# Loading of the last image pair: completion tracking for its two transfers, and the waits that use it

A Trainium2 kernel in raw Bass, reviewed for correctness before it was run.

## The reference

~~~python
import numpy as np
import jax
import jax.numpy as jnp
def _softmax(x, axis=-1):
    return jax.nn.softmax(x, axis=axis)
def _gelu(x):
    return jax.nn.gelu(x, approximate=True)
def _silu(x):
    return jax.nn.silu(x)
def _sigmoid(x):
    return jax.nn.sigmoid(x)
def _layernorm(x, axis=-1, eps=1e-5):
    m = jnp.mean(x, axis=axis, keepdims=True)
    v = jnp.var(x, axis=axis, keepdims=True)
    return (x - m) / jnp.sqrt(v + eps)
def _scatter_add(tgt, idx, src, axis=0):
    return tgt.at[idx].add(src)
def _segment_sum(src, seg, n):
    return jax.ops.segment_sum(src, seg, n)
kernel_name = 'mk_conv_preact_d1_conv_nchw32_a35970'
def setup_inputs(seed: int = 0):
    np.random.seed(seed)
    _w = jnp.asarray
    def _rec_inputs():
        import jax
        import jax.numpy as jnp
        _gk = jax.random.key(seed)
        x = -0.0002928 + 1 * jax.random.normal(jax.random.fold_in(_gk, 1), (8, 32, 128, 128), jnp.float32)
        return x
    x = _rec_inputs()
    def _L0_conv_setup():
        import jax, jax.numpy as jnp
        import numpy as np
        key = jax.random.key(seed)
        k1, k2, k3 = jax.random.split(key, 3)
        x = jax.random.normal(k1, (8, 32, 128, 128), dtype=jnp.float32)
        weight = jax.random.normal(k2, (32, 32, 3, 3), dtype=jnp.float32)
        bias = jax.random.normal(k3, (32,), dtype=jnp.float32)
        return {'x': x, 'weight': weight, 'bias': bias, 'stride': 1, 'padding': 1}
    _L0_conv_all = _L0_conv_setup()
    _L0_conv_in = {k: v for k, v in _L0_conv_all.items() if k in ('weight', 'bias', )}
    del _L0_conv_all
    return {
        "x": x,
        "L0_conv_weight": _L0_conv_in["weight"],
        "L0_conv_bias": _L0_conv_in["bias"],
    }
def reference(x, L0_conv_weight, L0_conv_bias):
    import jax
    import jax.numpy as jnp
    def _L0_conv_ref(x, weight, bias, stride, padding):
        import jax, jax.numpy as jnp
        import numpy as np
        B, C, H, W = x.shape
        O, _, K, _ = weight.shape
        fft_H = 2 ** int(np.ceil(np.log2(H + K - 1)))
        fft_W = 2 ** int(np.ceil(np.log2(W + K - 1)))
        px = jnp.pad(x, ((0, 0), (0, 0), (0, fft_H - H), (0, fft_W - W)))
        fx = jnp.fft.fft2(px, norm='ortho')
        pw = jnp.pad(weight, ((0, 0), (0, 0), (0, fft_H - K), (0, fft_W - K)))
        wf = jnp.fft.fft2(pw, norm='ortho')
        fout = jnp.einsum('bihw,oihw->bohw', fx, wf)
        sp = jnp.fft.ifft2(fout, norm='ortho').real
        out_h = (H + 2 * padding - K) // stride + 1
        out_w = (W + 2 * padding - K) // stride + 1
        sh = (fft_H - out_h) // 2
        sw = (fft_W - out_w) // 2
        out = sp[:, :, sh:sh + out_h, sw:sw + out_w]
        return out + bias[None, :, None, None]
    def _gn(v, G=16, eps=1e-5):
        B_, C_, H_, W_ = v.shape
        g = v.reshape(B_, G, C_ // G, H_, W_)
        m = jnp.mean(g, axis=(2, 3, 4), keepdims=True)
        s = jnp.var(g, axis=(2, 3, 4), keepdims=True)
        return ((g - m) / jnp.sqrt(s + eps)).reshape(v.shape)
    def _ln_c(v, eps=1e-6):
        m = jnp.mean(v, axis=1, keepdims=True)
        s = jnp.var(v, axis=1, keepdims=True)
        return (v - m) / jnp.sqrt(s + eps)
    def _ln_t(v, eps=1e-5):
        m = jnp.mean(v, axis=-1, keepdims=True)
        s = jnp.var(v, axis=-1, keepdims=True)
        return (v - m) / jnp.sqrt(s + eps)
    def _to_tokens(v):
        B_, C_, H_, W_ = v.shape
        return v.reshape(B_, C_, H_ * W_).transpose(0, 2, 1)
    def _from_tokens(t, like):
        B_, C_, H_, W_ = like.shape
        return t.transpose(0, 2, 1).reshape(B_, C_, H_, W_)
    x = x + _L0_conv_ref(_gn(x), L0_conv_weight, L0_conv_bias, 1, 1)
    return x
~~~

## The kernel before

This version passed the check below.

~~~python
import concourse.bass as bass
from concourse import mybir
F32 = mybir.dt.float32
AF = mybir.ActivationFunctionType
ALU = mybir.AluOpType
P = 128
EPS = 1e-5
FFT = 256
FILL = 8
BANK = 512
LANDED = 16
class Queues:
    def __init__(self, nc):
        self.nc = nc
        self.names = {"pe": nc.tensor, "dve": nc.vector, "act": nc.scalar, "pool": nc.gpsimd, "sp": nc.sync}
        self.sems = {}
        self.done = {}
        self.seen = {name: {} for name in self.names}
        self.kept = None
        for name in self.names:
            if name != "sp":
                self.sems[name] = nc.alloc_semaphore(f"done_{name}")
                self.done[name] = 0
    def semaphore(self, name):
        self.sems[name] = self.nc.alloc_semaphore(name)
        self.done[name] = 0
    def _learn(self, name, token):
        for of, value in token.items():
            self.seen[name][of] = max(self.seen[name].get(of, 0), value)
    def __call__(self, name, emit, *needs, mark=False, adds=None):
        engine, seen = self.names[name], self.seen[name]
        if name == "pe" and self.kept is not None:
            self.kept.append((emit, [(of, token[of]) for token, of in needs if seen.get(of, 0) < token[of]], mark))
            for token, of in needs:
                self._learn(name, token)
            if not mark:
                return None
            self.done[name] += 1
            return {**seen, name: self.done[name]}, name
        waits = {}
        for token, of in needs:
            if seen.get(of, 0) < token[of]:
                waits[of] = max(waits.get(of, 0), token[of])
        for token, of in needs:
            self._learn(name, token)
        waits = list(waits.items())
        for of, value in waits[:-1]:
            engine.wait_ge(self.sems[of], value)
        op = emit(engine)
        if waits:
            of, value = waits[-1]
            op.wait_op(self.sems[of], value, "sem-ge")
        if adds is not None:
            of, by = adds, LANDED
        elif mark:
            of, by = name, int(mark)
        else:
            return None
        op.then_inc(self.sems[of], by)
        self.done[of] += by
        return {**seen, of: self.done[of]}, of
    @staticmethod
    def ahead(token, by):
        token, of = token
        return {**token, of: token[of] - by}, of
    def emit_loop(self, times, steps):
        kept, self.kept = self.kept, None
        size = len(kept) // times
        assert size * times == len(kept)
        rounds = [kept[k * size : (k + 1) * size] for k in range(times)]
        seen, plan = {}, []
        for place in range(size):
            waits = {}
            for k in range(times):
                assert rounds[k][place][2] == rounds[0][place][2]
                for of, value in rounds[k][place][1]:
                    value -= k * steps[of]
                    if value > seen.get(of, 0):
                        seen[of] = waits[of] = value
            plan.append(waits)
        for waits in plan:
            for of, value in waits.items():
                assert 0 < value and value + (times - 1) * steps[of] <= self.done[of], (of, value)
        engine = self.names["pe"]
        values, at = {}, {}
        for of in steps:
            first = next(plan[place][of] for place in range(size) if of in plan[place])
            values[of] = engine.alloc_register(f"value_{of}")
            at[of] = first
            engine.reg_mov(values[of], at[of])
        begin = dict(at)
        with engine.Fori(0, times):
            for place in range(size):
                emit, _, mark = rounds[0][place]
                for of, value in plan[place].items():
                    if value != at[of]:
                        engine.reg_add(values[of], values[of], value - at[of])
                        at[of] = value
                    engine.wait_ge(self.sems[of], values[of])
                op = emit(engine)
                if mark:
                    op.then_inc(self.sems["pe"], 1)
            for of in steps:
                engine.reg_add(values[of], values[of], begin[of] + steps[of] - at[of])
def conv_preact_kernel(nc: bass.Bass, x: bass.AP, wb: bass.AP, out: bass.AP):
    NPAIR, _, _, H, W = x.shape
    B = 2 * NPAIR
    C = P // 4
    LO = (FFT - 2 * H) // 4 - 1
    N = H - LO
    ROWS = 11
    NCHUNK = N // ROWS
    REST = 6
    MOST = 126
    LAST = 24
    def sbuf(name, *shape):
        return nc.alloc_sbuf_tensor(name, list(shape), F32).ap()
    def psum(name, *shape):
        return nc.alloc_psum_tensor(name, list(shape), F32).ap()
    put = Queues(nc)
    pairs = [sbuf(f"x{pair}", P, 2, H, W) for pair in range(NPAIR)]
    xts = [pairs[img // 2][:, img % 2] for img in range(B)]
    wb_sb = sbuf("wb_sb", *wb.shape)
    loaded = {}
    def load(to, of, *needs, by="sp"):
        name = f"load{len(put.sems)}"
        put.semaphore(name)
        return put(by, lambda e: e.dma_start(to, of), *needs, adds=name)
    weights_in = load(wb_sb, wb, by="act")
    eps = sbuf("eps", P, 1)
    eps_ok = put("pool", lambda e: e.memset(eps, EPS * FFT * FFT), mark=True)
    loaded[0] = []
    for half in range(2):
        rows = slice(half * H // 2, (half + 1) * H // 2)
        loaded[0].append((rows.stop, load(xts[0][:, rows, :], x[0, :, 0, rows, :], eps_ok)))
    for img in range(1, 4):
        loaded[img] = [(H, load(xts[img], x[img // 2, :, img % 2]))]
    loaded[4] = loaded[5] = [(H, load(pairs[2], x[2]))]
    whole, begun = pairs[3].rearrange("p b h w -> p (b h w)"), (2 * H - LAST) * W
    source = x[3].rearrange("p b h w -> p (b h w)")
    begin = load(whole[:, :begun], source[:, :begun])
    loaded[6] = [(H, begin)]
    loaded[7] = [(H - LAST, begin), (H, load(whole[:, begun:], source[:, begun:]))]
    def rows_in(img, last):
        return [token for k, (_, token) in enumerate(loaded[img]) if k == 0 or loaded[img][k - 1][0] < last]
    NUMBERS = 8 * H * W
    pair = sbuf("pair", P, P // 2, 2)
    w_sb = sbuf("w_sb", P, 4 * P)
    half = sbuf("half", P, 2 * C)
    avg = sbuf("avg", P, P)
    warm = sbuf("warm", P, 1)
    idle = sbuf("idle", P, 1)
    bias_sb = sbuf("bias_sb", P, 1)
    turn = sbuf("turn", 6, 2, 4)[:, :, 0:2]
    pair_ok = put("pool", lambda e: e.memset(pair, 1.0 / NUMBERS), mark=True)
    for step, base in ((-1, 0), (1, 1)):
        pair_ok = put(
            "pool",
            lambda e: e.affine_select(
                out=pair, in_=pair, pattern=[[2 * step, P // 2], [0, 2]], base=base,
                channel_multiplier=-step, compare_op=ALU.is_ge, fill=0.0,
            ),
            pair_ok, mark=True,
        )
    pair2 = pair.rearrange("p a b -> p (a b)")
    pair_ok = put(
        "pool", lambda e: e.tensor_add(half, pair2[:, 0 : 2 * C], pair2[:, 2 * C : 4 * C]), pair_ok, mark=True
    )
    avg_ok = put(
        "pool",
        lambda e: e.tensor_add(
            avg.rearrange("p (q c) -> p q c", q=4), *(
                half[:, k * C : (k + 1) * C].unsqueeze(1).to_broadcast([P, 4, C]) for k in range(2)
            )
        ),
        pair_ok, mark=True,
    )
    put("act", lambda e: e.activation(warm, eps, AF.Sqrt), eps_ok)
    gs = [sbuf(f"g{k}", P, N, N) for k in range(2)]
    first_sums = sbuf("first_sums", P, 2, 2)
    sums = [sbuf(f"sums{k}", P, 3) for k in range(2)]
    unused = sbuf("unused", P, H * W)
    origins = [sbuf(f"origin{img}", P, 1) for img in range(B)]
    squares = [sbuf(f"square{img}", P, 1) for img in range(B)]
    variances = [sbuf(f"var{img}", P, 1) for img in range(B)]
    stds = [sbuf(f"std{img}", P, 1) for img in range(B)]
    rstds = [sbuf(f"rstd{img}", P, 2) for img in range(B)]
    pss = [psum(f"ps{k}", P, NCHUNK, BANK) for k in range(2)]
    ps_ms = psum("ps_m", P, BANK)
    ps_w = psum("ps_w", P, BANK)
    first_ok, pilot_ok, origin_ok, sums_ok, group_ok, means_read = {}, {}, {}, {}, {}, {}
    normal, conv_ok, biased, added = {}, {}, {}, {}
    def take_first(img, *needs):
        first_ok[img] = put(
            "pool", lambda e: e.tensor_copy(sums[(img - 1) % 2][:, 2:3], xts[img][:, 0, 0:1]),
            *rows_in(img, 1), *needs, *([group_ok[img - 3]] if img > 3 else []), mark=True,
        )
    def pilot(img):
        pilot_ok[img] = put(
            "pe", lambda e: e.matmul(ps_w[:, img : img + 1], avg, xts[img][:, 0, 0:1], start=True, stop=True),
            *rows_in(img, 1), avg_ok, mark=True,
        )
    def to_sum(img, part):
        return first_sums[:, part, :] if img == 0 else sums[img % 2]
    def parts(img):
        return [slice(0, H // 2), slice(H // 2, H)] if img == 0 else [slice(0, H)]
    def sum_up(img):
        sums_ok.setdefault(img, [])
        for k, rows in enumerate(parts(img)):
            piece = xts[img][:, rows, :].rearrange("p h w -> p (h w)")
            sums_ok[img].append(
                put(
                    "dve",
                    lambda e: e.tensor_reduce(to_sum(img, k)[:, 0:1], piece, mybir.AxisListType.X, ALU.add),
                    *rows_in(img, rows.stop), *([group_ok[img - 2]] if img > 1 else []), mark=True,
                )
            )
    def pilot_back(img):
        of = ps_w[:, img : img + 1] if img < 2 else ps_ms[:, 2:3]
        origin_ok[img] = put(
            "act",
            lambda e: e.activation(origins[img], of, AF.Identity, scale=-float(NUMBERS // 8)),
            pilot_ok[img] if img < 2 else group_ok[img - 1], mark=True,
        )
    def sum_squares(img):
        sums_ok.setdefault(img, [])
        for k, rows in enumerate(parts(img)):
            piece = xts[img][:, rows, :].rearrange("p h w -> p (h w)")
            sums_ok[img].append(
                put(
                    "act",
                    lambda e: e.activation(
                        unused[:, rows.start * W : rows.stop * W], piece, AF.Square, bias=origins[img],
                        accum_out=to_sum(img, k)[:, 1:2],
                    ),
                    origin_ok[img], *rows_in(img, rows.stop), *([group_ok[img - 2]] if img > 1 else []), mark=True,
                )
            )
    def group(img, part=0):
        last = len(parts(img)) - 1
        of = to_sum(img, part)
        ok = put(
            "pe",
            lambda e: e.matmul(
                ps_ms[:, 0 : of.shape[1]], avg, of, start=(part == 0), stop=(part == last)
            ),
            *(sums_ok[img][part :: last + 1]), *([first_ok[img + 1]] if img and img + 1 < B else []),
            avg_ok, *means_read.get(img - 1, ()), mark=part == last,
        )
        if part == last:
            group_ok[img] = ok
    def take_std(img):
        square_ok = put(
            "act",
            lambda e: e.activation(squares[img], ps_ms[:, 0:1], AF.Square, bias=origins[img]),
            group_ok[img], origin_ok[img], mark=True,
        )
        var_ok = put(
            "dve",
            lambda e: e.tensor_scalar(variances[img], ps_ms[:, 1:2], squares[img], None, op0=ALU.subtract),
            square_ok, mark=True,
        )
        std_ok = put(
            "act",
            lambda e: e.activation(stds[img], variances[img], AF.Sqrt, bias=eps, scale=float(FFT * FFT)),
            var_ok, mark=True,
        )
        rstd_ok = put("dve", lambda e: e.reciprocal(rstds[img][:, 0:1], stds[img]), std_ok, mark=True)
        shift_ok = put(
            "dve",
            lambda e: e.tensor_scalar(
                rstds[img][:, 1:2], ps_ms[:, 0:1], rstds[img][:, 0:1], -1.0, op0=ALU.mult, op1=ALU.mult
            ),
            rstd_ok, mark=True,
        )
        means_read[img] = (shift_ok,)
    def normalize(img):
        xt, g, rstd = xts[img], gs[img % 2], rstds[img]
        normal[img] = []
        if img + 1 == B:
            ok = put(
                "act",
                lambda e: e.activation(
                    g, xt[:, LO:H, LO:W], AF.Identity, bias=rstd[:, 1:2], scale=rstd[:, 0:1]
                ),
                *means_read[img], *rows_in(img, H), *conv_ok.get(img - 2, ()), mark=3,
            )
            normal[img] = [put.ahead(ok, 2), put.ahead(ok, 1)]
            sums_ok[B] = [ok, put("dve", lambda e: e.tensor_copy(idle, eps), eps_ok, mark=True)]
            return
        for rows in (slice(0, ROWS + 1), slice(ROWS + 1, N)) if img == 0 else (slice(0, N),):
            ok = put(
                "act",
                lambda e: e.activation(
                    g[:, rows, :], xt[:, LO + rows.start : LO + rows.stop, LO:W], AF.Identity,
                    bias=rstd[:, 1:2], scale=rstd[:, 0:1],
                ),
                *means_read[img], *rows_in(img, H), *conv_ok.get(img - 2, ()), mark=rows.start == 0,
            )
            if ok:
                normal[img].append(ok)
        pilot_back(img + 1)
        normal[img].append(origin_ok[img + 1])
    def add_bias(*imgs):
        xt = pairs[imgs[0] // 2] if len(imgs) == 2 else xts[imgs[0]].unsqueeze(1)
        low = xt[:, :, N:H, :].rearrange("p b h w -> p b (h w)")
        right = xt[:, :, 0:N, N:W]
        free = [token for img in imgs for token in (*normal[img], *sums_ok[img])]
        free += [bias_ok] + ([warm_ok] if 0 in imgs else [])
        marks = (len(imgs) == 2 or imgs[0] >= B - 2, True)
        tokens = [
            put("pool", lambda e: e.tensor_scalar(part, part, 1.0, bias_sb, op0=ALU.mult, op1=ALU.add), *free, mark=mark)
            for part, mark in zip((low, right), marks)
        ]
        for img in imgs:
            biased[img] = [token for token in tokens if token]
    def multiply(img, n, products=range(4)):
        g = gs[img % 2]
        ps = pss[img % 2][:, n, 0 : ROWS * N].rearrange("p (r w) -> p r w", w=N)
        for k in products:
            dr, dc = k // 2, k % 2
            rows = min(ROWS, N - dr - n * ROWS)
            top = n * ROWS + dr
            needs = [normal[img][min(n, 1)]] + added.get(img - 2, [])
            ok = put(
                "pe",
                lambda e, k=k, dc=dc, rows=rows, top=top: e.matmul(
                    ps[:, 0:rows, 0 : N - dc], w_sb[:, k * P : (k + 1) * P],
                    g[:, top : top + rows, dc:N],
                    start=(k == 0), stop=(k == 3),
                ),
                *needs, mark=k == 3,
            )
        if ok:
            conv_ok[img] = [ok]
    def add(img, first, last):
        part = xts[img][:, first * ROWS : last * ROWS, 0:N].rearrange("p (n r) w -> p n r w", r=ROWS)
        ps = pss[img % 2][:, first:last, 0 : ROWS * N].rearrange("p n (r w) -> p n r w", w=N)
        ok = put(
            "dve",
            lambda e: e.scalar_tensor_tensor(part, in0=ps, scalar=bias_sb, in1=part, op0=ALU.add, op1=ALU.add),
            *conv_ok[img], bias_ok, mark=True,
        )
        added.setdefault(img, []).append(ok)
    put.semaphore("stored")
    put.semaphore("moved")
    def store(to, of, *needs, by="sp"):
        return put(by, lambda e: e.dma_start(to, of), *needs, adds="moved" if by == "pool" else "stored")
    def finished(*imgs):
        return [token for img in imgs for token in (*biased[img], *added[img])]
    def keep_warm(first, times, *needs):
        piece = xts[0][:, first : first + FILL, :].rearrange("p h w -> p (h w)")
        for _ in range(times):
            ok = put(
                "pe", lambda e: e.matmul(pss[1][:, 0, :], avg, piece, start=True, stop=True),
                *rows_in(0, first + FILL), *needs, mark=True,
            )
        return ok
    pilot(0)
    pilot_back(0)
    sum_up(0)
    sum_squares(0)
    keep_warm(0, 2)
    group(0, 0)
    taps = wb_sb[:, 0 : 15 * C].rearrange("p (a b o) -> p a b o", a=5, b=3)
    w5 = w_sb.rearrange("p (dr dc r k) -> p dr dc r k", dr=2, dc=2, r=2)
    places = {
        0: ((0, slice(0, 1), slice(2, 3)), (1, slice(0, 2), slice(0, 2))),
        1: ((0, slice(0, 2), slice(1, 3)), (1, slice(1, 2), slice(0, 1))),
    }
    w_zero = put("pool", lambda e: e.memset(w_sb, 0.0), mark=True)
    for q in range(4):
        rin, cin = q // 2, q % 2
        to = slice(q * C, (q + 1) * C)
        bias_ok = put("pool", lambda e: e.tensor_copy(bias_sb[to, :], wb_sb[:, 15 * C : 15 * C + 1]), weights_in, mark=True)
        for dc, c, b in places[cin]:
            w_ok = put(
                "pool",
                lambda e: e.tensor_copy(
                    w5[to, :, dc, :, c.start * C : c.stop * C],
                    taps[:, 1 - rin : 5 - rin, b, :].rearrange("p (dr r) b o -> p dr r (b o)", dr=2),
                ),
                w_zero, weights_in, mark=True,
            )
    group(0, 1)
    warm_ok = keep_warm(0, 1, w_ok)
    pilot(1)
    take_std(0)
    normalize(0)
    take_first(2, w_ok)
    turned = put(
        "pool", lambda e: e.dma_start(turn, wb[0:6, 0 : 2 * C].rearrange("p (a b) -> p a b", a=2)[:, :, 0:2]),
        adds="moved",
    )
    sum_squares(1)
    sum_up(1)
    for img in range(B):
        more = img + 1 < B
        put.kept = []
    for img in range(B):
        multiply(img, 0)
        multiply(img, 1, range(3))
        if img:
            add(img - 1, 0, NCHUNK)
            if img == 2 or img == 4:
                late = [begin] if img == 2 else []
                store(out[img // 2 - 1], pairs[img // 2 - 1], *late, *finished(img - 2, img - 1))
            elif img > 4:
                store(out[(img - 1) // 2, :, (img - 1) % 2], xts[img - 1], *finished(img - 1))
        group(img + 1)
        multiply(img, 1, range(3, 4))
        if img + 1 < B:
            take_std(img + 1)
            normalize(img + 1)
            if img < B - 4:
                take_first(img + 3)
            if img == B - 5:
                take_first(img + 4)
            if img in (0, 2):
                add_bias(img, img + 1)
            elif img > 2:
                add_bias(img + 1)
        multiply(img, 2)
        if img + 2 < B:
            sum_squares(img + 2)
            sum_up(img + 2)
    xt, to = xts[B - 1], out[NPAIR - 1, :, 1]
    last = xt[:, H - REST : H, :].rearrange("p h w -> p (h w)")
    rest = to[:, H - REST : H, :].rearrange("p h w -> p (h w)")
    most = rest[0:MOST, :].rearrange("(b a) n -> a b n", b=3)
    moved = store(most, last[0:MOST, :], biased[B - 1][0], turned, by="pool")
    store(to[:, N : H - REST, :], xt[:, N : H - REST, :], biased[B - 1][0])
    store(rest[MOST:P, :], last[MOST:P, :], biased[B - 1][0])
    add(B - 1, 0, 2)
    add(B - 1, 2, NCHUNK)
    stored = store(to[:, 0:N, :], xt[:, 0:N, :], biased[B - 1][1], *added[B - 1])
    put.emit_loop(NPAIR, {"act": 2 * 5, "dve": 2 * 5, "pool": 2 * 2})
    number = put.sems["moved"].num
    closed = put("pool", lambda e: e.dma_reset(range(number, number + 1)), moved, mark=True)
    put("sp", lambda e: e.wait_ge(put.sems["pool"], closed[0]["pool"]))
    seen = {**put.seen["sp"], "moved": put.done["moved"], "pool": put.done["pool"]}
    for of, value in stored[0].items():
        seen[of] = max(seen.get(of, 0), value)
    assert all(seen.get(of, 0) == done for of, done in put.done.items()), (seen, put.done)
    numbers = sorted(sem.num for sem in put.sems.values())
    assert numbers == list(range(numbers[0], numbers[0] + len(numbers)))
    end = nc.sync.sem_clear(range(numbers[0], numbers[-1] + 1))
    end.wait_op(put.sems["stored"], put.done["stored"], "sem-ge")
def kernel(x, L0_conv_weight, L0_conv_bias):
    import numpy as np
    import concourse.bacc as bacc
    from concourse.bass_utils import run_bass_kernel_spmd
    x = np.asarray(x)
    B, C, H, W = x.shape
    weight = np.asarray(L0_conv_weight)
    arrays = {
        "x_dram": np.ascontiguousarray(
            x.reshape(B // 2, 2, C, H // 2, 2, W // 2, 2).transpose(0, 4, 6, 2, 1, 3, 5)
        ).reshape(B // 2, 4 * C, 2, H // 2, W // 2),
        "wb_dram": np.concatenate(
            [
                np.insert(weight.transpose(1, 2, 3, 0)[:, [1, 2, 0, 1]], 2, 0, axis=1).reshape(C, 15 * C),
                np.asarray(L0_conv_bias).reshape(C, 1),
                np.zeros((C, 15), x.dtype),
            ],
            axis=1,
        ),
    }
    nc = bacc.Bacc("TRN2", target_bir_lowering=False, num_devices=1)
    args = [
        nc.dram_tensor(name, a.shape, mybir.dt.from_np(a.dtype), kind="ExternalInput").ap()
        for name, a in arrays.items()
    ]
    shape = arrays["x_dram"].shape
    args.append(nc.dram_tensor("out_dram", shape, F32, kind="ExternalOutput").ap())
    conv_preact_kernel(nc, *args)
    r = run_bass_kernel_spmd(nc, [arrays], core_ids=[0])
    out = np.array(r.results[0]["out_dram"]).reshape(B // 2, P, 2, H // 2, W // 2)
    last = out[-1, :126, 1, -6:]
    last[:] = last.reshape(3, 42, *last.shape[1:]).transpose(1, 0, 2, 3).reshape(last.shape)
    out = out.reshape(B // 2, 2, 2, C, 2, H // 2, W // 2)
    return np.ascontiguousarray(out.transpose(0, 4, 3, 5, 1, 6, 2)).reshape(B, C, H, W)
~~~

## The change

The last image pair arrives in two transfers on the SP queue, a large one and a 24-row tail. This version lets `load` take a `shared` semaphore, so the tail adds its 16 to the semaphore of the first transfer. Images 6 and 7 then have one common token at the full count of 32. This saves a semaphore and simplifies the row bookkeeping in `loaded`.

~~~diff
--- before.py
+++ after.py
@@ -121,11 +121,12 @@
     pairs = [sbuf(f"x{pair}", P, 2, H, W) for pair in range(NPAIR)]
     xts = [pairs[img // 2][:, img % 2] for img in range(B)]
     wb_sb = sbuf("wb_sb", *wb.shape)
     loaded = {}
-    def load(to, of, *needs, by="sp"):
-        name = f"load{len(put.sems)}"
-        put.semaphore(name)
+    def load(to, of, *needs, by="sp", shared=None):
+        name = shared or f"load{len(put.sems)}"
+        if not shared:
+            put.semaphore(name)
         return put(by, lambda e: e.dma_start(to, of), *needs, adds=name)
     weights_in = load(wb_sb, wb, by="act")
     eps = sbuf("eps", P, 1)
     eps_ok = put("pool", lambda e: e.memset(eps, EPS * FFT * FFT), mark=True)
@@ -138,10 +139,9 @@
     loaded[4] = loaded[5] = [(H, load(pairs[2], x[2]))]
     whole, begun = pairs[3].rearrange("p b h w -> p (b h w)"), (2 * H - LAST) * W
     source = x[3].rearrange("p b h w -> p (b h w)")
     begin = load(whole[:, :begun], source[:, :begun])
-    loaded[6] = [(H, begin)]
-    loaded[7] = [(H - LAST, begin), (H, load(whole[:, begun:], source[:, begun:]))]
+    loaded[6] = loaded[7] = [(H, load(whole[:, begun:], source[:, begun:], shared=begin[1]))]
     def rows_in(img, last):
         return [token for k, (_, token) in enumerate(loaded[img]) if k == 0 or loaded[img][k - 1][0] < last]
     NUMBERS = 8 * H * W
     pair = sbuf("pair", P, P // 2, 2)
~~~

## The check

The check is the build for the chip, then a run in the instruction-level simulator with its race detector on. The run must end, and the outputs must be finite and agree with the reference within bounds. The ways it can end:

A. it passes
B. a data race: two accesses to the same memory (SBUF, PSUM or DRAM) that nothing orders, a PSUM bank conflict among them
C. a semaphore race: a wait that different increments can meet, or an increment or clear that is not ordered with a wait and can change what the wait sees
D. deadlock or hang: instructions wait on each other for ever, whether the build finds the cycle, the simulator stops, or the run times out
E. NaN or inf turns up in an output or on the way
F. wrong values: finite, but they differ from the reference by more than the check allows
G. a read of memory that was never written or still holds another tile's data, or an access out of bounds
H. the build refuses the kernel: no space, an operand or instruction that the hardware rules do not allow, or a check of the builder such as low-precision accumulation
I. the chip stops the program with an error

## The review, before the run

**Sizes.** H = W = 64, B = 8, N = 33 and `begun` = 104·64 = 6656 of 8192 elements per partition. The first transfer moves about 3.4 MB and the tail about 0.8 MB. They write disjoint columns of `pairs[3]`, so they do not race with each other.

**Names and counts.** Four engine semaphores exist first, so the weights use `load4` and `begin` gets `load11`. `begin[1]` is that name, so `shared=begin[1]` resolves and no second allocation happens. `put.done["load11"]` goes from 16 to 32. The semaphore numbers stay contiguous for the closing assertion.

**Readers of pair 3.** `loaded[6] = loaded[7]` holds one token at 32. `rows_in(6, 1)`, `rows_in(6, H)` and `rows_in(7, H)` all return it. Pool (`take_first(6)`) waits for 32, and ACT (`sum_squares(6)`) and DVE (`sum_up(6)`) have the same token among their needs. That value needs both full completions, so every read of `pairs[3]` is ordered after both writes. Later in-place adds and biases follow through `sums_ok` and `normal`, as before.

**The remaining user of `begin`.** The main loop still has `late = [begin] if img == 2 else []`, passed to `store(out[img // 2 - 1], pairs[img // 2 - 1], *late, ...)`. That token still says 16. Before this store, SP has learned only `eps_ok`, so `seen.get("load11", 0)` is 0. The first entry in `waits` is `load11 >= 16`, emitted through `engine.wait_ge` ahead of the other waits.

Two transfers now add 16 each to `load11`. The tail is issued directly after `begin`, with no wait between them. The Trainium skill's "DMA: Bandwidth & Descriptors" says the 16 increments come from engines that finish independently, and that two DMAs in flight on one semaphore can fill each other's count. With 128 partitions each transfer uses 16 engines. Eight engines that have finished both transfers give 8·2 = 16 while eight others have finished neither. Issue order on SP does not order completions. The value 16 therefore no longer identifies the end of `begin`; different sets of increments can meet this wait.

The wait only paces the store of pair 0 behind the loads, and that store does not touch `pairs[3]`. No wrong data or data race follows. What remains is an ambiguous wait, which a race detector that follows semaphores should report.

**Contrast with the other shared semaphores.** `stored` collects several unordered stores, but its only wait is at the full total, in `end.wait_op(put.sems["stored"], put.done["stored"], "sem-ge")`. `moved` is used twice, but the second transfer takes `turned` as a need, so nothing else is in flight when 16 is awaited. The intermediate wait on `load11` has no such protection.

**Closing assertion.** SP first learns 16, then 32 through Pool and DVE tokens in `biased` and `added`. `seen["load11"] == 32` holds, so the build does not stop there.

**Deadlock.** Both loads are issued before any store, and nothing they need depends on images 6 or 7. Every wait on `load11` is reachable.

**PE loop.** The kept matmuls wait only on `act`, `dve` and `pool`; marks and step counts are unchanged. PSUM banks, shapes, layout and numerics are untouched.

**Least trust:** `late = [begin]`, the 16-wait on a semaphore that now reaches 32. A pass would require the detector to treat two completions on the SP queue as ordered, or to ignore a wait that guards no data.

Chances: A 0.17, B 0.04, C 0.74, D 0.01, E 0.005, F 0.01, G 0.01, H 0.01, I 0.005.

Forecast: C

## The result

The version failed with a semaphore race.

~~~text
SemaphoreRace: SP (I-133) waits for semaphore $111 load11 >= 16, which can be met by SP (I-57) (incremented it to 16) and also by SP (I-58) (incremented it to 32): on hardware the wait may pass after either.
~~~

## The repair

A later version passed the same check. Against the failing version:

~~~diff
--- before.py
+++ after.py
@@ -122,10 +122,9 @@
     xts = [pairs[img // 2][:, img % 2] for img in range(B)]
     wb_sb = sbuf("wb_sb", *wb.shape)
     loaded = {}
-    def load(to, of, *needs, by="sp", shared=None):
-        name = shared or f"load{len(put.sems)}"
-        if not shared:
-            put.semaphore(name)
+    def load(to, of, *needs, by="sp"):
+        name = f"load{len(put.sems)}"
+        put.semaphore(name)
         return put(by, lambda e: e.dma_start(to, of), *needs, adds=name)
     weights_in = load(wb_sb, wb, by="act")
     eps = sbuf("eps", P, 1)
@@ -140,7 +139,8 @@
     whole, begun = pairs[3].rearrange("p b h w -> p (b h w)"), (2 * H - LAST) * W
     source = x[3].rearrange("p b h w -> p (b h w)")
     begin = load(whole[:, :begun], source[:, :begun])
-    loaded[6] = loaded[7] = [(H, load(whole[:, begun:], source[:, begun:], shared=begin[1]))]
+    loaded[6] = [(H, begin)]
+    loaded[7] = [(H - LAST, begin), (H, load(whole[:, begun:], source[:, begun:]))]
     def rows_in(img, last):
         return [token for k, (_, token) in enumerate(loaded[img]) if k == 0 or loaded[img][k - 1][0] < last]
     NUMBERS = 8 * H * W
@@ -212,7 +212,8 @@
                 put(
                     "dve",
                     lambda e: e.tensor_reduce(to_sum(img, k)[:, 0:1], piece, mybir.AxisListType.X, ALU.add),
-                    *rows_in(img, rows.stop), *([group_ok[img - 2]] if img > 1 else []), mark=True,
+                    *rows_in(img, rows.stop), *(rows_in(B - 1, H) if img == B - 2 else []),
+                    *([group_ok[img - 2]] if img > 1 else []), mark=True,
                 )
             )
     def pilot_back(img):
~~~

## Which parts matter

Each of these was run through the same check:

- only the part of the repair at lines 143 to 143 (from `loaded[6] = loaded[7] = [(H, load(whole[:, begun:], source[:, begun:],`) of the failing version: passed the check
- only the part of the repair at lines 215 to 215 (from `*rows_in(img, rows.stop), *([group_ok[img - 2]] if img > 1 else []), m`) of the failing version: failed with a semaphore race, as before

## Why

**The fault.** The failing version sends the tail of pair 3 on the semaphore of the transfer before it:

`loaded[6] = loaded[7] = [(H, load(whole[:, begun:], source[:, begun:], shared=begin[1]))]`

The token `begin` from the first transfer still says 16. One place still uses it:

`late = [begin] if img == 2 else []`

This goes as the first need into the store of pair 0, `store(out[img // 2 - 1], pairs[img // 2 - 1], *late, ...)`. Until then SP has learned nothing about `load11`. `Queues.__call__` therefore emits `engine.wait_ge(self.sems[of], value)` with `load11` and 16.

**The name.** Four engine semaphores exist first. The weights take `load4`, image 0 takes `load5` and `load6`, and images 1 to 3 take `load7` to `load9`. Pair 2 takes `load10` and `begin` takes `load11`, the name in the message. No other SP wait asks this semaphore for 16, so I-133 is this wait. I-57 and I-58 are the two loads of pair 3.

**The order of events.** SP issues `begin` and then the tail with no wait between them. Each adds 16 when complete, so `load11` ends at 32. The checker's run counted I-57 to 16 and I-58 to 32. Nothing orders the two completions, and nothing holds I-58 back until the wait for 16 has passed. If the tail lands first, the wait is met by the tail. With partial increments, eight engines done with both transfers also give 16. The number 16 no longer means that `begin` has landed, and that is what the message reports.

The wait for 32 is sound. ACT, DVE and Pool read pair 3 only after that value, which requires both transfers in full.

**What the repair does.** The hunk at line 143 restores `loaded[6] = [(H, begin)]` and gives the tail its own `load(...)`. Only `begin` can then raise `load11`, to 16, and the wait in `late` has one meaning. Run alone, this hunk passed. It cures the fault rather than hiding it: the wait stays, and the second increment is gone.

The cure does not need the other two hunks:

- Taking `shared` out of `load` is tidying. The passing run of line 143 alone left the parameter in place, with no call using it.
- The added `rows_in(B - 1, H) if img == B - 2` makes DVE's sum of image 6 wait for the tail as well. Alone it failed with the same race. The version before the change also passed without it, so correctness did not need it.

**Other remedies, not run.** Making `late` use the common token at 32, or dropping `late`, would also leave no wait for 16 on `load11`. Each changes when the store of pair 0 may start.

**Not settled.** The check reports the semaphore race and nothing after it. That the outputs would have been right is reasoned from the code and was not run.

## On a chip

By the Trainium skill's "DMA: Bandwidth & Descriptors", two DMAs in flight on one semaphore can fill each other's count, so on a chip the wait could pass before `begin` has landed. By the code, this wait only delays a store that reads pair 0 and writes `out[0]`, while all readers of pair 3 come only after 32; the harm expected is a changed start time for that store, not wrong data. No chip run is shown.

## The review in hindsight

The review was right in both letter and cause. The deciding step was to search for what still held the old token after `loaded` was rewritten: "That token still says 16." It then checked that the wait is really emitted ("`seen.get("load11", 0)` is 0") and that nothing separates the two loads.

Its count of semaphore names gave `load11`, which the message confirms. Its comparison with `stored` and `moved` explains why those shared semaphores are not reported: one is awaited only at its total, the other has its second transfer ordered behind the first.

It also kept the ambiguous wait apart from a data race, since the guarded store touches none of the bytes of pair 3. That put the weight on C rather than B.

## What to carry to other kernels

When a change lets a second DMA add to an existing semaphore, list every wait on that semaphore, including those through old tokens used only for pacing. With DMAs, a wait below the total is sound only if later increments cannot arrive before the ones it counts; issue order on one queue does not give that. Give each transfer in flight its own semaphore, or wait only for the full total. A wait that guards no data can still fail the check, as this one did.
